# A change to a kernel

A Trainium2 kernel in raw Bass. Each change is traced through the code before it is run; then its result is given, and at the end why.

## The inputs

From the reference program:

~~~python
kernel_name = 'mk_decoder_postln_d1_seqx_r4_9b294b'
~~~

The reference program's inputs, by name, type and shape:

~~~text
x: float32 [4, 512, 256]
ctx_1024: float32 [4, 512, 256]
mask_Bx1x1xS2_ff0: float32 [4, 1, 1, 512]
L0_attn_Wq: float32 [256, 256]
L0_attn_bq: float32 [256]
L0_attn_Wk: float32 [256, 256]
L0_attn_bk: float32 [256]
L0_attn_Wv: float32 [256, 256]
L0_attn_bv: float32 [256]
L0_attn_Wg: float32 [256, 1]
L0_attn_bg: float32 [1]
L0_xattn_Wq: float32 [256, 256]
L0_xattn_bq: float32 [256]
L0_xattn_Wk: float32 [256, 256]
L0_xattn_bk: float32 [256]
L0_xattn_Wv: float32 [256, 256]
L0_xattn_bv: float32 [256]
L0_xattn_Wo: float32 [256, 256]
L0_xattn_bo: float32 [256]
L0_ffn_clip_x: float32 [1]
L0_ffn_clip_down: float32 [1]
L0_ffn_w_gate: float32 [704, 256]
L0_ffn_w_up: float32 [704, 256]
L0_ffn_w_down: float32 [256, 704]
~~~

## The kernel

This version passes the check below. Parts that the changes do not touch are left out, as marked.

~~~python
import math
from contextlib import ExitStack
import numpy as np
import concourse.bass as bass
from concourse import mybir
F32 = mybir.dt.float32
BF16 = mybir.dt.bfloat16
F16 = mybir.dt.float16
I32 = mybir.dt.int32
ALU = mybir.AluOpType
ACT = mybir.ActivationFunctionType
AX = mybir.AxisListType
P = 128
B, S, H = 4, 512, 256
NH, DH = 16, 16
I = 704
HC = H // P
CH = NH // HC
NT = S // P
GH = 4
NG = NH // GH
TG = GH * NT
VC = 32
IT = -(-I // P)
ISZ = [min(P, I - P * i) for i in range(IT)]
PARTS = 3
SPLIT_Q = (0, 1, 2, 0, 1, 0)
SPLIT_K = (0, 0, 0, 1, 1, 2)
SK = len(SPLIT_Q) * DH
SM = SK + PARTS * GH
SILUS = 4
RING = 4
MUL_KT = (0, 2)
DVE_LAG, ACT_LAG, POOL_LAG = 2, 0, 1
NP = 8
QMAX = 127.0
MAGIC = 12582912.0
LN_SHIFT = 43
EPS = 1e-5
LOW = -3.0e38
SCALE = 1.0 / math.sqrt(DH)
FT = B * S // P
TC = B * S // 512
STACK_DMAS = 2 * PARTS
class Step:
    def __init__(self, p1, shift, p2, norm, fetch, stacks):
        self.p1, self.shift, self.p2, self.norm, self.fetch, self.stacks = p1, shift, p2, norm, fetch, stacks
        self.items = [[] for _ in range(TG)]
# ... lines 49 to 77 left out
QUIET_SLOTS = (0, 1, 4, 5, 8, 9, 12, 13)
LONG_SLOTS = (1, 5, 9, 13)
def long_job(job):
    return job[0] in ("q", "k", "v", "wo") or job[0] == "gate" and job[2] == 0
def make_plan():
    groups = [("s", 0, g) for g in range(NG)]
    for b in range(1, B):
        groups += [("s", b, g) for g in range(NG)] + [("c", b - 1, g) for g in range(NG)]
    groups += [("c", B - 1, g) for g in range(NG)]
    steps = []
    def add(group=None, tasks=(), at=(), fetch=(), stacks=None):
        p1 = None if group is None else groups.index(group)
        last = steps[-1] if steps else None
        if stacks is None:
            stacks = [p1 + 1] if p1 is not None and p1 + 1 < len(groups) else []
        s = Step(p1, last and last.p1, last and last.shift, last and last.p2, list(fetch), list(stacks))
        if s.shift is not None:
            at = [(0, ("shift", s.shift, 0)), (0, ("shift", s.shift, 1)), (1, ("shift", s.shift, 2)),
                  (1, ("shift", s.shift, 3)), (5, ("m", s.shift)), (6, ("load_m", s.shift))] + list(at)
        if s.norm is not None:
            at = [(1, ("last_context", s.norm, 0)), (2, ("last_context", s.norm, 1)), (2, ("oT", s.norm)),
                  (4, ("norm", s.norm))] + list(at)
        for slot, job in at:
            s.items[slot].append(job)
        for lo, hi, task in tasks:
            jobs, after = expand(task), lo
            for k, job in enumerate(jobs):
                slot = max(after, min(hi, lo + k * (hi - lo + 1) // len(jobs)))
                if job[0] in BANK_JOBS:
                    near = [i for i in (LONG_SLOTS if long_job(job) else QUIET_SLOTS)
                            if slot <= i <= slot + 1 and not any(j[0] in BANK_JOBS for j in s.items[i])]
                    slot = near[0] if near else slot
                    after = min(slot + 1, TG - 1)
                s.items[slot].append(job)
        for slot in range(1, TG):
            if any(job[0] in BANK_JOBS for job in s.items[slot - 1]):
                continue
            s.items[slot - 1] += [("half", *job) for job in s.items[slot] if long_job(job)]
        steps.append(s)
    add(("s", 0, 0), stacks=[2, 3], fetch=[("xT", 1)],
# ... lines 118 to 152 left out
    add(tasks=[(8, 15, ("wo", B - 1)), (15, 15, ("ln2", B - 1))])
    return groups, steps
PEN_OPS = 7
PROLOGUE = [("gate", 0, 0), ("gates", 0), ("diagonals", 0)] \
    + [("q", "s", 0, 0), ("middle", "q", "s", 0, 0), ("low", "q", "s", 0, 0),
       ("k", "s", 0, 0), ("middle", "k", "s", 0, 0), ("low", "k", "s", 0, 0),
       ("gate", 0, 1), ("reach", 0),
       ("q", "s", 0, 1), ("middle", "q", "s", 0, 1), ("low", "q", "s", 0, 1),
       ("k", "s", 0, 1), ("middle", "k", "s", 0, 1), ("low", "k", "s", 0, 1)] \
    + expand(("pens", 0, range(NT))) + [("ln", 0), ("own_rows",)]
BANK_JOBS = ("q", "k", "v", "gate", "lpB", "x1T", "c2T", "wo", "wturn", "m", "norm")
def every_job(steps):
    return PROLOGUE + [job for s in steps for slot in s.items for job in slot]
def decoder_layer(nc, a, out):
    groups, steps = make_plan()
    every = every_job(steps)
    every_set = set(every)
    unit = {job: n for n, job in enumerate(j for j in every if j[0] in BANK_JOBS)}
    qk_at = {job: n for n, job in enumerate(j for j in every if j[0] in ("q", "k"))}
    def last_self(b):
        return groups.index(("s", b, NG - 1))
    def last_cross(b):
        return groups.index(("c", b, NG - 1))
    with ExitStack() as whole:
        def sem(name):
            return whole.enter_context(nc.semaphore(name))
        ps = whole.enter_context(nc.psum_tensor("ps", [P, 8, 512], F32))
        MAX_BANKS, EXP_BANKS, PV_BANK, SIDE_BANKS = (0, 1), (2, 3, 4), 5, (6, 7)
        parts_d = {(x, w): nc.dram_tensor(f"parts_{x}{w}", (B, HC, PARTS, DH, CH, S), BF16, kind="Internal").ap()
                   for x in "qk" for w in "sc"}
        def sb(name, shape, dt, ctx=whole):
            return ctx.enter_context(nc.sbuf_tensor(name, shape, dt))
        ident_f = sb("ident_f", [P, P], F32)
        ident_b = sb("ident_b", [P, P], BF16)
        ident_h = sb("ident_h", [P, P], F16)
        ones_f = sb("ones_f", [P, P], F32)
        x2 = sb("x2", [P, FT, H], F32)
        gateT = sb("gateT", [P, HC, I], BF16)
        upT = sb("upT", [P, HC, I], BF16)
        downT = sb("downT", [P, IT, H], BF16)
        w_scale = sb("w_scale", [P, 2 * IT + HC], F32)
        down_row = sb("down_row", [P, H], F32)
        amax = sb("amax", [P, IT + IT * TC // 2], F32)
        clips = sb("clips", [P, 2], F32)
        table_call = sb("table_call", [P, 2], F32)
        sig = sb("sig", [P, 2], F32)
        scal = sb("scal", [P, 9], F32)
        stats = sb("stats", [P, NT, 6], F32)
        mv = sb("mv", [P, 2, NT, 2], F32)
# ... lines 202 to 206 left out
        att = ExitStack()
        W = {n: sb("w_" + n, [P, HC, H], F32, att) for n in ("qs", "ks", "vs", "qc", "kc", "vc", "o")}
# ... lines 209 to 212 left out
        bias_o = sb("bias_o", [P, H], F32, att)
        dist = sb("dist", [P, 2 * S - P], I32, att)
        neg_abs = sb("neg_abs", [P, 2 * S - P], F32, att)
        mask_row0 = sb("mask_row0", [P, S], F32, att)
        mask_col = sb("mask_col", [P, B, NT], F32, att)
        QS = sb("QS", [P, RING, GH, S], BF16, att)
        KS = sb("KS", [P, RING, GH, S], BF16, att)
        xT = sb("xT", [P, 2, HC, S], F32, att)
        cT = sb("cT", [P, HC, S], F32, att)
        proj = sb("proj", [P, 2, S], F32, att)
        rest = sb("rest", [P, S], F32, att)
        parts = sb("parts", [P, 2, PARTS, S], BF16, att)
        z_row = sb("z_row", [P, S], F32, att)
        z_col = sb("z_col", [P, NT], F32, att)
        w_col = sb("w_col", [P, NT], F32, att)
        reach = sb("reach", [P, NT], F32, att)
        pen = sb("pen", [P, NT, S], F32, att)
        pen_a = sb("pen_a", [P, S], F32, att)
        pen_b = sb("pen_b", [P, S], F32, att)
        lp = sb("lp", [P, NT, S], F32, att)
        lpT_hi = sb("lpT_hi", [P, NT - len(MUL_KT), S], F16, att)
        lpT_lo = sb("lpT_lo", [P, NT - len(MUL_KT), S], F16, att)
        penT = sb("penT", [P, len(MUL_KT), S], F32, att)
        V = {w: sb("v_" + w, [P, NT, NH, VC], F32, att) for w in "sc"}
        probs = sb("probs", [P, NP, S], F32, att)
        unused = sb("unused", [P, 2, S], BF16, att)
        mx = sb("mx", [P, 2, NT, GH], F32, att)
        mrest = sb("mrest", [P, NT, GH], F32, att)
        mparts = sb("mparts", [P, NT, PARTS, GH], BF16, att)
        own_rows = sb("own_rows", [VC, GH], BF16, att)
        mT = sb("mT", [PARTS * GH, S], BF16, att)
        oT = sb("oT", [P, S], F32, att)
        rsum = sb("rsum", [P, NT, GH], F32, att)
        ctxt = {w: sb("ctx_" + w, [P, NT, H], F32, att) for w in "sc"}
        x1 = sb("x1", [P, 2, NT, H], F32, att)
        x1T = sb("x1T", [P, HC, S], F32, att)
        c2T = sb("c2T", [P, HC, S], F32, att)
        mask_rest = sb("mask_rest", [P, B - 1, S], F32, att)
        w_int = neg_abs[:, 0:IT * H // 2].bitcast(BF16).rearrange("p (a b) -> p a b", a=IT)
        w_diag = dist[:, 0:H].bitcast(F32).rearrange("p (c n) -> p c n", c=HC)
        w_raws = [t[:, :, :].rearrange("p a b -> p (a b)") for t in (pen, lp)] \
            + [V["s"][:, :, :, :].rearrange("p a b c -> p (a b c)")]
        w_raw = [r[:, 0:IT * H].rearrange("p (a b) -> p a b", a=IT) for r in w_raws[0:2]]
        att.close()
        ffn = ExitStack()
        h_all = sb("h_all", [P, IT, B * S], F32, ffn)
        h_int = sb("h_int", [P, IT, B * S], BF16, ffn)
        xq = sb("xq", [P, FT, H], BF16, ffn)
        xqT = sb("xqT", [P, HC, B * S], BF16, ffn)
        x_round = sb("x_round", [P, FT, H], F32, ffn)
        silu = sb("silu", [P, SILUS, 512], F32, ffn)
        ups = sb("ups", [P, 2, 512], F32, ffn)
        y = sb("y", [P, TC, NT, H], F32, ffn)
        f_scale = sb("f_scale", [P, 2 * IT], F32, ffn)
        out_row = sb("out_row", [P, H], F32, ffn)
        ffn.close()
        loaded = {n: sem("loaded_" + n) for n in ("gate", "qk", "v", "keys", "queries", "masks", "xT", "cT", "xres0", "xres1", "mask0", "mask1")}
        w_loaded = [sem(f"ffn_weight_loaded{n}") for n in range(3)]
        consts = sem("consts_made")
        biases = sem("biases_scaled")
        side_full = [sem("side_bank_full0"), sem("side_bank_full1")]
# ... lines 274 to 283 left out
        max_scores = sem("scores_for_max")
        max_done = sem("max_done")
        own_rows_made = sem("own_rows_made")
        shift_made = sem("shift_parts_made")
        shift_loaded = sem("shift_in_stack")
        exp_scores = sem("scores_for_exp")
        exp_done = sem("exp_done")
        pv_done = sem("context_products")
        o_copied = sem("context_copied")
# ... lines 293 to 332 left out
        def bank(u):
            return ps[:, SIDE_BANKS[u % 2], :]
        def bank_bf(u):
            return bank(u).bitcast(BF16)
        def before(eng, u):
            if u >= 2:
                eng.wait_ge(side_free[u % 2], u // 2)
        def full(eng, u):
            eng.wait_ge(side_full[u % 2], u // 2 + 1)
        def used(eng, *units):
            for bank_no in (0, 1):
                mine = [u // 2 + 1 for u in units if u % 2 == bank_no]
                if mine:
                    eng.wait_ge(side_free[bank_no], max(mine))
        def strip(t):
            return neg_abs[:, (NT - 1 - t) * P:(NT - 1 - t) * P + S]
        def norms_of(kind, b):
            return [unit[("norm", groups.index((kind, b, g)))] for g in range(NG)]
        log_kt = [kt for kt in range(NT) if kt not in MUL_KT]
        def logs(b, kt):
            return len(log_kt) * b + log_kt.index(kt) + 1
        def multiplied(n, kt):
            before_n = sum(k == "s" for k, _, _ in groups[:n])
            return GH * (len(MUL_KT) * before_n + MUL_KT.index(kt) + 1)
        slots = [(s, i) for s in steps for i in range(TG)]
        def slots_behind(lag):
            for k in range(len(slots) + lag):
                s, i = slots[k] if k < len(slots) else (None, None)
                before_s, before_i = slots[k - lag] if k >= lag else (None, None)
                yield s, i, before_s.items[before_i] if before_s else []
        def units_of(t):
            return [unit[job] for job in expand(t) if job in unit]
        def mask_row(b):
            return mask_rest[:, b - 1, :] if b else mask_row0[:, :]
        def by_pool(n):
            return n % 3 == 2
        def pools(n):
            return sum(by_pool(i) for i in range(n))
        def hidden(eng, n):
            if by_pool(n):
                eng.wait_ge(h_pool_made, pools(n + 1))
            else:
                eng.wait_ge(h_made, n + 1 - pools(n + 1))
        block = whole.enter_context(nc.Block())
        @block.sync
        def _(sp):
            def rows(w):
                return w.rearrange("(c p) n -> p c n", p=P)
# ... lines 381 to 386 left out
            def store_parts(jobs):
                for job in jobs:
                    if job[0] == "low":
                        what, kind, b, c = job[1:]
                        w = qk_at[job[1:]]
                        sp.wait_ge(parts_made[w % 2], w // 2 + 1)
                        sp.dma_start(parts_d[(what, kind)][b, c].rearrange("a d h n -> (d h) a n"),
                                     parts[:, w % 2, :, :]).then_inc(parts_stored[w % 2], 16)
            def load_stack(n):
# ... lines 396 to 399 left out
                if n >= RING:
                    sp.wait_ge(exp_scores, TG * (n - RING + 1))
                slot, h = n % RING, GH * (g % 2)
                q_rows = parts_d[("q", kind)][b, g // 2, :, :, h:h + GH, :].rearrange("a d h n -> (a d) h n")
                for lo, hi in ((0, 3), (3, 5), (5, 6)):
                    sp.dma_start(QS[lo * DH:hi * DH, slot, :, :], q_rows[0:(hi - lo) * DH, :, :])\
                        .then_inc(stack_loaded[slot], 16)
                for part, (lo, hi) in enumerate(((0, 3), (3, 5), (5, 6))):
                    k_rows = parts_d[("k", kind)][b, g // 2, part, :, h:h + GH, :]
                    sp.dma_start(KS[lo * DH:hi * DH, slot, :, :],
                                 k_rows.unsqueeze(0).broadcast_to((hi - lo, DH, GH, S)))\
                        .then_inc(stack_loaded[slot], 16)
            first = [job for job in PROLOGUE if job[-1] == 0]
            store_parts(first)
# ... lines 414 to 416 left out
            def load_weight(n):
                src = a[("w_gate", "w_up", "w_down")[n]]
                if n == 2:
                    for c in range(HC):
                        sp.dma_start(w_raws[2][:, c * I:(c + 1) * I], src[c * P:(c + 1) * P, :])\
                            .then_inc(w_loaded[n], 16)
                else:
                    sp.dma_start(w_raw[n][:, 0:IT - 1, :], rows(src[0:P * (IT - 1), :])).then_inc(w_loaded[n], 16)
                    sp.dma_start(w_raw[n][0:ISZ[-1], IT - 1, :], src[P * (IT - 1):I, :]).then_inc(w_loaded[n], 16)
            def fetch(what, b):
# ... lines 427 to 454 left out
                else:
# ... lines 456 to 459 left out
                    elif n == 1:
                        used(sp, *units_of(("lpB", B - 1)))
                        sp.wait_ge(max_done, TG * (last_self(B - 1) + 1))
                    else:
                        sp.wait_ge(pv_done, NT * (last_self(B - 1) + 1))
# ... lines 465 to 484 left out
        def _(pool):
            g = nc.gpsimd
            made = 0
            def const(ins):
                nonlocal made
                made += 1
                ins.then_inc(consts, 1)
                pool.wait_ge(consts, made)
# ... lines 493 to 509 left out
            def inverse_deviation():
                nonlocal norms
                norms += 1
                pool.wait_ge(var_made, norms)
                k = norms % 2
                link(g.tensor_scalar(rstd[:, k, :], mv[:, k, :, 1], EPS, None, ALU.add))
                g.tensor_tensor(rstd[:, k, :], rstd[:, k, :], minus_half[:, :], ALU.pow).then_inc(rstd_made, 1)
            def link(ins):
                nonlocal chain
                chain += 1
                ins.then_inc(pool_step, 1)
                pool.wait_ge(pool_step, chain)
            def multiply(n, i):
                T = TG * n + i
                kt = i // GH
                if groups[n][2] == 0 and i % GH == 0:
                    used(pool, unit[("lpB", groups[n][1], kt)])
                pool.wait_ge(exp_done, T + 1)
                g.tensor_tensor(probs[:, T % NP, :], probs[:, T % NP, :], penT[:, MUL_KT.index(kt), :], ALU.mult)\
                    .then_inc(pen_applied, 1)
            def do(job):
                if job[0] in ("q", "k"):
                    w = qk_at[job]
                    used(pool, unit[job])
                    if w:
                        pool.wait_ge(parts_made[(w - 1) % 2], (w - 1) // 2 + 1)
                    g.tensor_tensor(rest[:, :], proj[:, w % 2, :], parts[:, w % 2, 0, :], ALU.subtract)\
                        .then_inc(rest_made, 1)
                elif job[0] == "low":
                    w = qk_at[job[1:]]
                    pool.wait_ge(middle_made, w + 1)
                    g.tensor_tensor(parts[:, w % 2, 2, :], rest[:, :], parts[:, w % 2, 1, :], ALU.subtract)\
                        .then_inc(parts_made[w % 2], 1)
                elif job[0] in ("x1stats", "x2stats") and job[2] == NT - 1:
                    inverse_deviation()
                elif job[0] == "x1bias":
                    used(pool, *[unit[("x1T", job[1], c)] for c in range(HC)])
                    pool.wait_ge(loaded["queries"], 16 * 3)
                    rows = x1[:, job[1] % 2, :, :]
                    g.tensor_tensor(rows, rows, bias_o[:, :].unsqueeze(1).broadcast_to((P, NT, H)), ALU.add)\
                        .then_inc(x1_biased, 1)
            for job in PROLOGUE:
                do(job)
            for s, i, items in slots_behind(POOL_LAG):
                if s is not None and s.p2 is not None and groups[s.p2][0] == "s" and i // GH in MUL_KT:
                    multiply(s.p2, i)
                for job in items:
# ... lines 557 to 578 left out
        def _(act):
            s_ = nc.scalar
            def copy_out(dst, src, u):
                return s_.activation(dst, src, ACT.Copy).then_inc(side_free[u % 2], 1)
            def do(job):
                what, u = job[0], unit.get(job)
                if u is not None and what not in ("v", "wo", "norm") and job != ("wturn", 2, 2):
                    full(act, u)
                if what in ("q", "k"):
# ... lines 588 to 594 left out
                    for dst in (proj[:, w % 2, :], parts[:, w % 2, 0, :]):
                        ins = s_.activation(dst, bank(u), ACT.Identity, bias=bias_qk[:, col, c:c + 1],
                                            scale=SCALE if what == "q" else 1.0)
                    ins.then_inc(side_free[u % 2], 1)
                elif what == "middle":
                    w = qk_at[job[1:]]
                    act.wait_ge(rest_made, w + 1)
                    s_.activation(parts[:, w % 2, 1, :], rest[:, :], ACT.Copy).then_inc(middle_made, 1)
                elif what == "gate":
                    b, i = job[1:]
                    if b:
                        act.wait_ge(pen_made, b)
                    if i == 0:
                        s_.activation(z_col[:, :], bank(u)[:, 0:NT], ACT.Exp, bias=bg[:, :], scale=-1.0)\
                            .then_inc(side_free[u % 2], 1)
                    else:
                        copy_out(z_row[:, :], bank(u), u)
                elif what == "reach":
                    if job[1]:
                        act.wait_ge(pen_made, job[1])
                    act.wait_ge(gates_made, job[1] + 1)
                    s_.activation(reach[:, :], w_col[:, :], ACT.Exp, scale=math.log(S - 2.0)).then_inc(reach_exp, 1)
                elif what == "ln":
                    b = job[1]
                    act.wait_ge(pen_made, b + 1)
                    if b:
                        act.wait_ge(max_done, TG * (last_self(b - 1) + 1))
                        used(act, *units_of(("lpB", b - 1))[2:])
                    s_.activation(lp[:, :, :], pen[:, :, :], ACT.Ln, scale=2.0 ** LN_SHIFT).then_inc(lp_made, 1)
                elif what == "lpB":
                    b, kt = job[1:]
                    if b:
                        if kt in MUL_KT:
                            act.wait_ge(pen_applied, multiplied(last_self(b - 1), kt))
                        else:
                            act.wait_ge(exp_scores, TG * last_self(b - 1) + GH * (kt + 1))
                    if kt in MUL_KT:
                        s_.activation(penT[:, MUL_KT.index(kt), :], bank(u), ACT.Copy, scale=2.0 ** LN_SHIFT)\
                            .then_inc(side_free[u % 2], 1)
                    else:
                        s_.activation(lpT_hi[:, log_kt.index(kt), :], bank(u), ACT.Copy).then_inc(lp_hi_made, 1)
                elif what == "x1T":
                    copy_out(x1T[:, job[2], :], bank(u), u)
# ... lines 638 to 644 left out
                elif what == "load_m":
                    n = job[1]
                    used(act, unit[("m", n)])
                    act.dma_start(QS[SK:SM, n % RING, :, :], mT[:, :].unsqueeze(1).broadcast_to((PARTS * GH, GH, S)))\
                        .then_inc(shift_loaded, 16)
                elif what == "oT":
                    n = job[1]
                    act.wait_ge(pv_done, NT * (n + 1))
                    if n:
                        full(act, unit[("norm", n - 1)])
                    s_.activation(oT[:, :], ps[:, PV_BANK, :], ACT.Copy).then_inc(o_copied, 1)
                elif what == "wturn":
                    n, i = job[1:]
                    if n < 2:
                        copy_out((gateT, upT)[n][:, i, :], bank_bf(u)[:, 0:I], u)
                    elif i == 0:
                        copy_out(downT[:, 0:4, :].rearrange("p a b -> p (a b)"), bank_bf(u)[:, 0:4 * H], u)
                    elif i == 1:
                        s_.activation(downT[:, 4, :], bank_bf(u)[:, 0:H], ACT.Copy)
                        copy_out(downT[0:ISZ[5], 5, :], bank_bf(u)[0:ISZ[5], H:2 * H], u)
            def exponential(n, i):
                kind, b, g = groups[n]
                T = TG * n + i
                act.wait_ge(exp_scores, T + 1)
                if i % GH == 0 and T >= NP:
                    act.wait_ge(pv_done, (T - NP) // GH + 1)
                if kind == "c" and i == 0:
                    act.wait_ge(mask_col_made, 1)
                bias = mask_col[:, b, i // GH:i // GH + 1] if kind == "c" else 0.0
                s_.activation(probs[:, T % NP, :], ps[:, EXP_BANKS[T % 3], :], ACT.Exp, bias=bias)\
                    .then_inc(exp_done, 1)
            act.wait_ge(gate_ready, 1)
            for job in PROLOGUE:
                do(job)
            for s, i, items in slots_behind(ACT_LAG):
                if s is not None and s.p2 is not None:
                    exponential(s.p2, i)
                for job in items:
                    do(job)
            act.wait_ge(loaded["masks"], 16 * 2)
            s_.activation(sig[:, :], clips[:, :], ACT.Exp, scale=-1.0).then_inc(f_exp, 1)
            act.wait_ge(f_exp, 1)
            s_.activation(table_call[:, :], clips[:, :], ACT.Silu).then_inc(table_ready, 1)
            def take_x(c):
                act.wait_ge(xq_turned, c + 1)
                s_.activation(xqT[:, :, c * 512:(c + 1) * 512],
                              ps[:, 4 + c, :].bitcast(BF16).rearrange("p (c n) -> p c n", c=HC), ACT.Copy)\
                    .then_inc(xqT_made, 1)
            take_x(0)
            act.wait_ge(scales_made, 1)
            for n in range(IT * TC):
# ... lines 696 to 699 left out
                if n >= SILUS:
                    hidden(act, n - SILUS)
                s_.activation(silu[0:m, n % SILUS, :], ps[0:m, 2 * (n % 4), :], ACT.Silu, scale=f_scale[0:m, it:it + 1])\
                    .then_inc(silu_made, 1)
                if by_pool(n):
                    k = pools(n)
                    if k >= 2:
                        act.wait_ge(h_pool_made, k - 1)
                    s_.activation(ups[0:m, k % 2, :], ps[0:m, 2 * (n % 4) + 1, :], ACT.Copy,
                                  scale=f_scale[0:m, IT + it:IT + it + 1]).then_inc(up_made, 1)
            def integers(tc):
                cols = slice(tc * 512, (tc + 1) * 512)
                for i, (lo, hi) in enumerate(H_GROUPS):
                    m = ISZ[lo]
                    act.wait_ge(h_rounded, len(H_GROUPS) * (tc - 1) + i + 1)
                    s_.activation(h_int[0:m, lo:hi, cols], h_all[0:m, lo:hi, cols], ACT.Copy, bias=-MAGIC)\
                        .then_inc(h_ints, 1)
            for tc in range(1, TC):
                integers(tc)
            for tc in range(TC):
# ... lines 720 to 722 left out
                for t in range(NT):
                    ins = s_.activation(y[:, tc, t, :], y[:, tc, t, :], ACT.Identity,
                                        bias=shift_y[:, k, t:t + 1], scale=rstd[:, k, t:t + 1])
                ins.then_inc(y_made, 1)
        @block.vector
        def _(dve):
# ... lines 729 to 731 left out
            def leave(ins):
                nonlocal chain
                chain += 1
                ins.then_inc(dve_step, 1)
            def settle():
                nonlocal settled
                if settled < chain:
                    dve.wait_ge(dve_step, chain)
                    settled = chain
            def link(ins):
                leave(ins)
                settle()
            def shift_part(n, k):
                m = mx[:, n % 2, :, :]
                if k == 0:
                    leave(v.tensor_scalar(mparts[:, :, 0, :], m, -1.0, None, ALU.mult))
                elif k == 1:
                    leave(v.scalar_tensor_tensor(mrest[:, :, :], m, -1.0, mparts[:, :, 0, :], ALU.mult, ALU.subtract))
                elif k == 2:
                    leave(v.tensor_copy(mparts[:, :, 1, :], mrest[:, :, :]))
                else:
                    v.tensor_tensor(mparts[:, :, 2, :], mrest[:, :, :], mparts[:, :, 1, :], ALU.subtract)\
                        .then_inc(shift_made, 1)
            def row_max(n, i):
                kind, b, g = groups[n]
                j, t = i // NT, i % NT
                if kind == "s" and g == 0 and i == 0:
                    dve.wait_ge(lp_made, b + 1)
                dve.wait_ge(max_scores, TG * n + i + 1)
                v.tensor_tensor_reduce(out=unused[:, i % 2, :], in0=ps[:, MAX_BANKS[i % 2], :],
                                       in1=lp[:, t, :] if kind == "s" else mask_row(b),
                                       scale=1.0, scalar=LOW, op0=ALU.add, op1=ALU.max,
                                       accum_out=mx[:, n % 2, t, j:j + 1]).then_inc(max_done, 1)
            def normalise(n):
                kind, b, g = groups[n]
                u = unit[("norm", n)]
                full(dve, u)
                if n:
                    used(dve, unit[("norm", n - 1)])
                o = bank(u).rearrange("p (t j d) -> p t j d", t=NT, j=GH)
                link(v.reciprocal(rsum[:, :, :], o[:, :, :, DH]))
                v.tensor_tensor(
                    ctxt[kind][:, :, GH * DH * g:GH * DH * (g + 1)].rearrange("p t (j d) -> p t j d", j=GH),
                    o[:, :, :, 0:DH], rsum[:, :, :].unsqueeze(3).broadcast_to((P, NT, GH, DH)), ALU.mult)\
                    .then_inc(side_free[u % 2], 1)
            def statistics(src, t):
                ins = v.bn_stats(stats[:, t, :], src[:, t, :])
                if t == NT - 1:
                    link(ins)
                    k = (norms[0] + 1) % 2
                    norms[0] += 1
                    for i in range(NT):
                        ins = v.bn_aggr(mv[:, k, i, :], stats[:, i, :])
                    ins.then_inc(var_made, 1)
            def normal(dst, src, t, done):
                if t == 0:
                    dve.wait_ge(rstd_made, norms[0])
                k = norms[0] % 2
                ins = v.tensor_scalar(dst, src, mv[:, k, t, 0:1], rstd[:, k, t:t + 1], ALU.subtract, ALU.mult)
                if t == NT - 1:
                    ins.then_inc(done, 1)
            def round_to(dst, src, inverse):
                link(v.tensor_scalar(dst, src, inverse, -QMAX - 1.0, ALU.mult, ALU.max))
                return v.tensor_scalar(dst, dst, QMAX, MAGIC, ALU.min, ALU.add)
            def penalty(b, t, k):
                wi, zi, ri = w_col[:, t:t + 1], z_col[:, t:t + 1], reach[:, t:t + 1]
                if t == 0 and k == 0:
                    dve.wait_ge(reach_made, b + 1)
                    used(dve, unit[("gate", b, 1)])
# ... lines 801 to 830 left out
                                         apply_absolute_value=True))
                    v.tensor_scalar(scl[:, 0:IT - 1], scl[:, 0:IT - 1], 1.0 / QMAX, None, ALU.mult)
                    link(v.tensor_scalar(scl[0:m, IT - 1:IT], scl[0:m, IT - 1:IT], 1.0 / QMAX, None, ALU.mult))
                    v.reciprocal(w_inv[:, 0:IT - 1], scl[:, 0:IT - 1])
                    link(v.reciprocal(w_inv[0:m, IT - 1:IT], scl[0:m, IT - 1:IT]))
                else:
                    scl = w_scale[:, 2 * IT:2 * IT + HC]
                    link(v.tensor_reduce(scl, w_raws[2][:, 0:HC * I].rearrange("p (c n) -> p c n", c=HC), AX.X,
                                         ALU.max, apply_absolute_value=True))
                    link(v.tensor_scalar(scl, scl, 1.0 / QMAX, None, ALU.mult))
                    link(v.reciprocal(w_inv[:, 0:HC], scl))
            def round_weight(n, i):
                if n and i == 0:
                    for c in range(HC):
                        full(dve, unit[("wturn", n - 1, c)])
                if n < 2:
                    m = ISZ[i]
                    r, dst, inverse = w_raw[n][0:m, i, :], w_int[0:m, i, :], w_inv[0:m, i:i + 1]
                else:
                    cols = slice(i * I, (i + 1) * I)
                    r, dst, inverse = w_raws[2][:, cols], int_rows[:, cols], w_inv[:, i:i + 1]
                    v.tensor_scalar(w_diag[:, i, :], ident_f[:, :], w_scale[:, 2 * IT + i:2 * IT + i + 1], None,
                                    ALU.mult)
                link(round_to(r, r, inverse))
                ins = v.tensor_scalar(dst, r, -MAGIC, None, ALU.add)
                if i == (IT if n < 2 else HC) - 1:
                    ins.then_inc(w_quantised, 1)
            def do(job):
                what, u = job[0], unit.get(job)
                if what in ("shift", "pen", "x1stats", "gates", "diagonals"):
                    settle()
                if what == "gates":
                    used(dve, unit[("gate", job[1], 0)])
                    link(v.tensor_scalar(z_col[:, :], z_col[:, :], 1.0, None, ALU.add))
                    link(v.reciprocal(z_col[:, :], z_col[:, :]))
                    v.tensor_scalar(w_col[:, :], z_col[:, :], -1.0, 1.0, ALU.mult, ALU.add)\
                        .then_inc(gates_made, 1)
                elif what == "diagonals":
                    if job[1] == 0:
                        dve.wait_ge(consts, 7 + PARTS)
                    for t in range(NT):
                        ins = v.tensor_scalar(pen_a[:, t * P:(t + 1) * P], ident_f[:, :], z_col[:, t:t + 1], None,
                                              ALU.mult)
# ... lines 874 to 877 left out
                elif what == "own_rows":
                    dve.wait_ge(consts, 5 + PARTS)
                    v.tensor_copy(KS[SK:SK + VC, :, :, :].rearrange("p r j n -> p j r n"),
                                  own_rows[:, :].unsqueeze(2).unsqueeze(3).broadcast_to((VC, GH, RING, S)))\
                        .then_inc(own_rows_made, 1)
# ... lines 883 to 888 left out
                elif what == "shift":
                    n, k = job[1:]
                    if k == 0:
                        dve.wait_ge(max_done, TG * (n + 1))
                        if n:
                            full(dve, unit[("m", n - 1)])
# ... lines 895 to 910 left out
                elif what == "lpB":
# ... lines 912 to 915 left out
                    if b:
                        dve.wait_ge(exp_scores, TG * last_self(b - 1) + GH * (kt + 1))
                    k = log_kt.index(kt)
                    v.tensor_tensor(lpT_lo[:, k, :], bank(u), lpT_hi[:, k, :], ALU.subtract)\
# ... lines 920 to 965 left out
            dve.wait_ge(consts, 4)
            link(v.tensor_copy(neg_abs[:, :], dist[:, :]))
            link(v.scalar_tensor_tensor(neg_abs[:, :], neg_abs[:, :], -1.0, neg_abs[:, :], ALU.mult, ALU.min))
            dve.wait_ge(loaded["qk"], 16 * 3)
# ... lines 970 to 978 left out
            def whole_max(cols, which, dst):
                link(v.tensor_reduce(scal[:, 0:1], amax[:, cols], AX.X, ALU.max))
                v.tensor_copy(scal[:, 1:2], scal[:, 0:1]).then_inc(f_top, 1)
                dve.wait_ge(f_bank, 2 * which + 1)
                link(v.tensor_reduce(scal[0:1, 2:3], ps[0:1, 6, 0:P], AX.X, ALU.max))
                link(v.tensor_scalar(scal[0:1, 3:4], scal[0:1, 2:3], sig[0:1, which:which + 1], 1.0 / QMAX,
                                     ALU.mult, ALU.mult))
                v.tensor_copy(scal[0:1, 4:5], scal[0:1, 3:4]).then_inc(f_top, 1)
                dve.wait_ge(f_bank, 2 * which + 2)
                link(v.tensor_copy(scal[:, dst:dst + 1], ps[:, 7, 0:1]))
                link(v.reciprocal(scal[:, dst + 1:dst + 2], scal[:, dst:dst + 1]))
# ... lines 990 to 995 left out
            def quantise_x(c):
                rows = slice(c * NT, (c + 1) * NT)
                link(round_to(x_round[:, rows, :], x2[:, rows, :], scal[:, 6:7]))
                v.tensor_scalar(xq[:, rows, :], x_round[:, rows, :], -MAGIC, None, ALU.add).then_inc(xq_made, 1)
# ... lines 1000 to 1009 left out
            def hidden_max(k):
                it, tc, m = 2 * k // TC, 2 * k % TC, ISZ[2 * k // TC]
                hidden(dve, 2 * k)
                hidden(dve, 2 * k + 1)
                v.tensor_reduce(amax[0:m, IT + k:IT + k + 1], h_all[0:m, it, tc * 512:(tc + 2) * 512], AX.X, ALU.max,
                                apply_absolute_value=True).then_inc(h_maxima, 1)
# ... lines 1016 to 1028 left out
            def round_h(tc):
                for lo, hi in H_GROUPS:
                    rows, cols = ISZ[lo], slice(tc * 512, (tc + 1) * 512)
                    h, ints = h_all[0:rows, lo:hi, cols], h_int[0:rows, lo:hi, cols]
                    ins = v.tensor_scalar(h, h, scal[0:rows, 8:9], MAGIC, ALU.mult, ALU.add)
                    if tc:
                        ins.then_inc(h_rounded, 1)
                    else:
                        link(ins)
                        link(v.tensor_scalar(ints, h, -MAGIC, -QMAX - 1.0, ALU.add, ALU.max))
                        v.tensor_scalar(ints, ints, QMAX, None, ALU.min).then_inc(h_clipped, 1)
            def clip_h(tc):
                for i, (lo, hi) in enumerate(H_GROUPS):
                    ints = h_int[0:ISZ[lo], lo:hi, tc * 512:(tc + 1) * 512]
                    dve.wait_ge(h_ints, len(H_GROUPS) * (tc - 1) + i + 1)
                    v.tensor_scalar(ints, ints, -QMAX - 1.0, QMAX, ALU.max, ALU.min).then_inc(h_clipped, 1)
            round_h(0)
# ... lines 1046 to 1071 left out
        def _(pe):
            mm, tr = nc.tensor.matmul, nc.tensor.transpose
            def do(job):
                half = job[0] == "half"
# ... lines 1076 to 1078 left out
                halves = (0,) if half else (1,) if ("half", *job) in every_set else (0, 1)
                if u is not None and 0 in halves:
                    before(pe, u)
                if what in ("q", "k"):
                    kind, b, c = job[1:]
                    src = (x1T if what == "q" else cT) if kind == "c" else xT[:, b % 2, :, :]
                    if src is x1T:
                        used(pe, *[unit[("x1T", b, k)] for k in range(HC)])
                        pe.wait_ge(loaded["queries"], 16 * 3)
                    elif src is cT:
                        pe.wait_ge(loaded["cT"], 16 * (b + 1))
                        pe.wait_ge(loaded["keys"], 16 * 3)
                    elif not b:
                        pe.wait_ge(loaded["qk"], 16 * 3)
                    else:
                        pe.wait_ge(loaded["xT"], 16 * b)
                    for k in halves:
                        ins = mm(bank(u), W[what + kind][:, k, c * P:(c + 1) * P], src[:, k, :],
                                 start=k == 0, stop=k == HC - 1)
                    if not half:
                        ins.then_inc(side_full[u % 2], 1)
                elif what == "v":
# ... lines 1101 to 1104 left out
                elif what == "gate":
                    b, i = job[1:]
                    if b and i == 0:
                        pe.wait_ge(loaded["xT"], 16 * b)
                    if i == 0:
                        for t in [t for h in halves for t in range(h * NT // 2, (h + 1) * NT // 2)]:
                            for k in range(HC):
                                ins = mm(bank(u)[:, t:t + 1], xT[:, b % 2, k, t * P:(t + 1) * P], wg[:, k:k + 1],
                                         start=k == 0, stop=k == HC - 1)
                    else:
                        pe.wait_ge(diagonals_made, b + 1)
                        ins = mm(bank(u), ones_f[:, :], pen_a[:, :], start=True, stop=True)
                    if not half:
                        ins.then_inc(side_full[u % 2], 1)
                elif what == "lpB":
# ... lines 1120 to 1146 left out
                elif what == "wturn":
# ... lines 1148 to 1160 left out
                                         ints[:, c * I + it * P:c * I + it * P + ISZ[it]], ident_b[:, :])
                    else:
                        for c in range(HC):
                            ins = mm(bank(u)[:, c * P:(c + 1) * P], ones_f[:, :], w_diag[:, c, :],
                                     start=True, stop=True)
                    ins.then_inc(side_full[u % 2], 1)
            def turn(u, tiles):
                for i, x in enumerate(tiles):
                    ins = tr(bank(u)[:, i * P:(i + 1) * P], x, ident_f[:, :])
                ins.then_inc(side_full[u % 2], 1)
            def products(u, i, src, w, halves):
                for tt in halves:
                    for k in range(HC):
                        ins = mm(bank(u)[:, tt * H:(tt + 1) * H], src[:, k, (2 * i + tt) * P:(2 * i + tt + 1) * P],
                                 w[:, k, :], start=k == 0, stop=k == HC - 1)
                if 1 in halves:
                    ins.then_inc(side_full[u % 2], 1)
            def max_tile(n, i):
                j, t, slot = i // NT, i % NT, n % RING
                if i == 0:
                    pe.wait_ge(stack_loaded[slot], 16 * STACK_DMAS * (n // RING + 1))
                if TG * n + i >= 2:
                    pe.wait_ge(max_done, TG * n + i - 1)
                mm(ps[:, MAX_BANKS[i % 2], :], QS[0:SK, slot, j, t * P:(t + 1) * P], KS[0:SK, slot, j, :],
                   start=True, stop=True).then_inc(max_scores, 1)
            def exp_tile(n, i):
                kind, b, g = groups[n]
                kt, j, slot, T = i // GH, i % GH, n % RING, TG * n + i
                if i == 0:
                    pe.wait_ge(shift_loaded, 16 * (n + 1))
                    if n == 0:
                        pe.wait_ge(own_rows_made, 1)
                logged = kind == "s" and kt not in MUL_KT
                if logged and g == 0 and j == 0:
                    used(pe, unit[("lpB", b, kt)])
                if T >= 3:
                    pe.wait_ge(exp_done, T - 2)
                o = ps[:, EXP_BANKS[T % 3], :]
                ins = mm(o, KS[0:SM, slot, j, kt * P:(kt + 1) * P], QS[0:SM, slot, j, :],
                         start=True, stop=not logged)
                if logged:
                    k = log_kt.index(kt)
                    mm(o, ident_h[:, :], lpT_hi[:, k, :], start=False, stop=False)
                    ins = mm(o, ident_h[:, :], lpT_lo[:, k, :], start=False, stop=True)
                ins.then_inc(exp_scores, 1)
            def context(n, kt, half):
                kind, b, g = groups[n]
                q = slice(half * S // 2, (half + 1) * S // 2)
                if kt == 0 and half == 0:
                    if n:
                        pe.wait_ge(o_copied, n)
                used(pe, unit[("v", kind, b, kt // 2)])
                T = TG * n + GH * kt
                if kind == "s" and kt in MUL_KT:
                    pe.wait_ge(pen_applied, multiplied(n, kt))
                else:
                    pe.wait_ge(exp_done, T + GH)
                for j in range(GH):
                    ins = mm(ps[VC * j:VC * (j + 1), PV_BANK, q], V[kind][:, kt, GH * g + j, :],
                             probs[:, (T + j) % NP, q], start=kt == 0 and half == 0,
                             stop=kt == NT - 1 and half == 1)
                if half:
                    ins.then_inc(pv_done, 1)
            pe.wait_ge(loaded["gate"], 16 * 3)
            for job in PROLOGUE:
                do(job)
            pe.wait_ge(loaded["v"], 16 * 2)
            pe.wait_ge(consts, N_CONSTS)
            max_tile(0, 0)
            max_tile(0, 1)
            for s in steps:
                for i in range(TG):
                    if s.p1 is not None and TG * s.p1 + i + 2 < TG * len(groups):
                        max_tile(s.p1 + (i + 2) // TG, (i + 2) % TG)
                    if s.p2 is not None:
                        exp_tile(s.p2, i)
                        if i % GH >= 2 and i > GH:
                            context(s.p2, i // GH - 1, i % GH - 2)
                    for job in s.items[i]:
                        do(job)
            def move_max(which):
                pe.wait_ge(f_top, 2 * which + 1)
                tr(ps[0:1, 6, 0:P], scal[:, 1:2], ident_f[:, :]).then_inc(f_bank, 1)
                pe.wait_ge(f_top, 2 * which + 2)
                mm(ps[:, 7, 0:1], ones_f[0:1, :], scal[0:1, 4:5], start=True, stop=True).then_inc(f_bank, 1)
            move_max(0)
            def turn_x(n):
                pe.wait_ge(xq_made, n + 1)
                for c in range(HC):
                    for t in range(NT):
                        o = (c * NT + t) * P
                        ins = tr(ps[:, 4 + n, :].bitcast(BF16)[:, o:o + P], xq[:, n * NT + t, c * P:(c + 1) * P],
                                 ident_b[:, :])
                ins.then_inc(xq_turned, 1)
            turn_x(0)
            for n in range(IT * TC):
# ... lines 1257 to 1266 left out
                for z, w in enumerate((gateT, upT)):
                    for k in range(HC):
                        ins = mm(ps[0:m, 2 * (n % 4) + z, :], w[:, k, it * P:it * P + m],
                                 xqT[:, k, tc * 512:(tc + 1) * 512], start=k == 0, stop=k == HC - 1)
                ins.then_inc(gu_full, 1)
            move_max(1)
            for tc in range(TC):
                pe.wait_ge(h_clipped, len(H_GROUPS) * (tc + 1))
                for q in range(NT):
                    o = ps[:, 2 * tc + q // 2, (q % 2) * H:(q % 2 + 1) * H]
                    for it in range(IT):
                        m = ISZ[it]
                        col = (NT * tc + q) * P
                        ins = mm(o, h_int[0:m, it, col:col + P], downT[0:m, it, :], start=it == 0, stop=it == IT - 1)
                ins.then_inc(down_full, 1)
H_GROUPS = ((0, 3), (3, IT - 1), (IT - 1, IT))
N_CONSTS = 12 + PARTS
def kernel(**inputs):
# ... lines 1285 to 1290 left out
    def by_dim(w):
        return w.reshape(*w.shape[:-1], HC, CH, DH).swapaxes(-1, -2).reshape(w.shape)
    def on_rows(w):
        return np.broadcast_to(w, (P, w.shape[-1]))
    def by_partition(w):
        return w.reshape(-1, P).T
# ... lines 1297 to 1312 left out
    for name, v in arrays.items():
        v = np.ascontiguousarray(v)
        sent[f"in_{name}"] = v
        args[name] = nc.dram_tensor(f"in_{name}", v.shape, mybir.dt.from_np(v.dtype), kind="ExternalInput").ap()
    out = nc.dram_tensor("out", (B * S, H), F32, kind="ExternalOutput").ap()
# ... lines 1318 to 1321 left out
~~~

## The check

Each version is built for the chip and then run in the instruction-level simulator with its race detector on. The run must end, and the outputs must be finite and agree with the reference within bounds. A version can fail by a data race, a semaphore race, a deadlock, NaN or inf, wrong values, a read of memory that it has not written, or a refusal by the build. The simulator fills memory that was never written with NaN and refuses most reads of bytes that still belong to an earlier tile. The race detector takes semaphore waits and drains, with what follows from them, as order. Queue order serves between TensorE's matmuls and transposes, except in the row-tile case below; on another engine it does not order a compute instruction's write after an earlier compute instruction's read, whatever the distance. It also counts as data races, when nothing orders them, two engines on one PSUM bank and 32-partition quadrant, reads included; two matmuls from different row tiles of one tiling mode into one bank and quadrant; and two Pool instructions in which different Q7 cores both read or both write the same 16 partitions, the cores being counted from each operand's start partition. A wait on an engine's compute instruction covers its earlier compute instructions. Most reads of SBUF or PSUM bytes last written under another tensor's name are refused, padding included.

## Change 1, to the kernel above

~~~diff
--- before.py
+++ after.py
@@ -177,7 +177,8 @@
         def sem(name):
             return whole.enter_context(nc.semaphore(name))
         ps = whole.enter_context(nc.psum_tensor("ps", [P, 8, 512], F32))
-        MAX_BANKS, EXP_BANKS, PV_BANK, SIDE_BANKS = (0, 1), (2, 3, 4), 5, (6, 7)
+        MAX_BANKS, EXP_BANKS, PV_BANK, SIDE_BANKS = (0, 1, 2), (3, 4), 5, (6, 7)
+        AHEAD = len(MAX_BANKS)
         parts_d = {(x, w): nc.dram_tensor(f"parts_{x}{w}", (B, HC, PARTS, DH, CH, S), BF16, kind="Internal").ap()
                    for x in "qk" for w in "sc"}
         def sb(name, shape, dt, ctx=whole):
@@ -235,7 +236,6 @@
         penT = sb("penT", [P, len(MUL_KT), S], F32, att)
         V = {w: sb("v_" + w, [P, NT, NH, VC], F32, att) for w in "sc"}
         probs = sb("probs", [P, NP, S], F32, att)
-        unused = sb("unused", [P, 2, S], BF16, att)
         mx = sb("mx", [P, 2, NT, GH], F32, att)
         mrest = sb("mrest", [P, NT, GH], F32, att)
         mparts = sb("mparts", [P, NT, PARTS, GH], BF16, att)
@@ -249,6 +249,7 @@
         c2T = sb("c2T", [P, HC, S], F32, att)
         mask_rest = sb("mask_rest", [P, B - 1, S], F32, att)
         w_int = neg_abs[:, 0:IT * H // 2].bitcast(BF16).rearrange("p (a b) -> p a b", a=IT)
+        unused = dist[:, 0:AHEAD * S // 2].bitcast(BF16).rearrange("p (a n) -> p a n", a=AHEAD)
         w_diag = dist[:, 0:H].bitcast(F32).rearrange("p (c n) -> p c n", c=HC)
         w_raws = [t[:, :, :].rearrange("p a b -> p (a b)") for t in (pen, lp)] \
             + [V["s"][:, :, :, :].rearrange("p a b c -> p (a b c)")]
@@ -671,7 +672,7 @@
                 if kind == "c" and i == 0:
                     act.wait_ge(mask_col_made, 1)
                 bias = mask_col[:, b, i // GH:i // GH + 1] if kind == "c" else 0.0
-                s_.activation(probs[:, T % NP, :], ps[:, EXP_BANKS[T % 3], :], ACT.Exp, bias=bias)\
+                s_.activation(probs[:, T % NP, :], ps[:, EXP_BANKS[T % len(EXP_BANKS)], :], ACT.Exp, bias=bias)\
                     .then_inc(exp_done, 1)
             act.wait_ge(gate_ready, 1)
             for job in PROLOGUE:
@@ -758,7 +759,7 @@
                 if kind == "s" and g == 0 and i == 0:
                     dve.wait_ge(lp_made, b + 1)
                 dve.wait_ge(max_scores, TG * n + i + 1)
-                v.tensor_tensor_reduce(out=unused[:, i % 2, :], in0=ps[:, MAX_BANKS[i % 2], :],
+                v.tensor_tensor_reduce(out=unused[:, (TG * n + i) % AHEAD, :], in0=ps[:, MAX_BANKS[(TG * n + i) % AHEAD], :],
                                        in1=lp[:, t, :] if kind == "s" else mask_row(b),
                                        scale=1.0, scalar=LOW, op0=ALU.add, op1=ALU.max,
                                        accum_out=mx[:, n % 2, t, j:j + 1]).then_inc(max_done, 1)
@@ -849,6 +850,7 @@
                 else:
                     cols = slice(i * I, (i + 1) * I)
                     r, dst, inverse = w_raws[2][:, cols], int_rows[:, cols], w_inv[:, i:i + 1]
+                    dve.wait_ge(max_done, TG * len(groups))
                     v.tensor_scalar(w_diag[:, i, :], ident_f[:, :], w_scale[:, 2 * IT + i:2 * IT + i + 1], None,
                                     ALU.mult)
                 link(round_to(r, r, inverse))
@@ -1179,9 +1181,9 @@
                 j, t, slot = i // NT, i % NT, n % RING
                 if i == 0:
                     pe.wait_ge(stack_loaded[slot], 16 * STACK_DMAS * (n // RING + 1))
-                if TG * n + i >= 2:
-                    pe.wait_ge(max_done, TG * n + i - 1)
-                mm(ps[:, MAX_BANKS[i % 2], :], QS[0:SK, slot, j, t * P:(t + 1) * P], KS[0:SK, slot, j, :],
+                if TG * n + i >= AHEAD:
+                    pe.wait_ge(max_done, TG * n + i + 1 - AHEAD)
+                mm(ps[:, MAX_BANKS[(TG * n + i) % AHEAD], :], QS[0:SK, slot, j, t * P:(t + 1) * P], KS[0:SK, slot, j, :],
                    start=True, stop=True).then_inc(max_scores, 1)
             def exp_tile(n, i):
                 kind, b, g = groups[n]
@@ -1193,9 +1195,9 @@
                 logged = kind == "s" and kt not in MUL_KT
                 if logged and g == 0 and j == 0:
                     used(pe, unit[("lpB", b, kt)])
-                if T >= 3:
-                    pe.wait_ge(exp_done, T - 2)
-                o = ps[:, EXP_BANKS[T % 3], :]
+                if T >= len(EXP_BANKS):
+                    pe.wait_ge(exp_done, T + 1 - len(EXP_BANKS))
+                o = ps[:, EXP_BANKS[T % len(EXP_BANKS)], :]
                 ins = mm(o, KS[0:SM, slot, j, kt * P:(kt + 1) * P], QS[0:SM, slot, j, :],
                          start=True, stop=not logged)
                 if logged:
@@ -1226,12 +1228,12 @@
                 do(job)
             pe.wait_ge(loaded["v"], 16 * 2)
             pe.wait_ge(consts, N_CONSTS)
-            max_tile(0, 0)
-            max_tile(0, 1)
+            for i in range(AHEAD):
+                max_tile(0, i)
             for s in steps:
                 for i in range(TG):
-                    if s.p1 is not None and TG * s.p1 + i + 2 < TG * len(groups):
-                        max_tile(s.p1 + (i + 2) // TG, (i + 2) % TG)
+                    if s.p1 is not None and TG * s.p1 + i + AHEAD < TG * len(groups):
+                        max_tile(s.p1 + (i + AHEAD) // TG, (i + AHEAD) % TG)
                     if s.p2 is not None:
                         exp_tile(s.p2, i)
                         if i % GH >= 2 and i > GH:
~~~

### Trace

1. The hunks in order.
- Bank map: MAX_BANKS (0,1,2), EXP_BANKS (3,4), AHEAD = 3. Bank 2 changes owner.
- `unused` loses its own tensor (2 × 512 bf16, 2048 bytes). The att tensors from `mx` on move down by 2048.
- `unused` becomes a bf16 view of `dist`, three slots.
- `exponential` reads bank `T % 2` of EXP_BANKS.
- `row_max` indexes output and bank by `(TG*n+i) % 3`.
- `round_weight`, n = 2, gains `dve.wait_ge(max_done, TG * len(groups))`.
- `max_tile` waits `max_done` at T+1-3 and indexes its bank by T % 3.
- `exp_tile` waits `exp_done` at T+1-2, with two banks.
- The PE loop issues three max tiles first and then runs three ahead.

2. Max banks. Can a matmul overwrite scores still being read? T = 0, 1, 2 use banks 0, 1, 2 without a wait. T = 3 uses bank 0 and waits `max_done` >= 1, the reduction of T = 0. T = 16 uses bank 1 and waits 14, so T = 13 (bank 1) is read. T = 511 uses bank 1 and waits 509, so T = 508 (bank 1) is read. 16 is not a multiple of 3, but writer and reader both use TG*n+i, so they agree across groups.

3. Exp banks. T = 0 and 1 use banks 3 and 4. T = 2 waits `exp_done` >= 1 and takes bank 3; T = 511 waits 510, so T = 509 (bank 4) is read. A logged tile's three matmuls stay in one bank on TensorE, in order, and the increment is on the last. The max and exp sets are disjoint, so no other engine meets PE in a bank here.

4. View size. `dist` has 2*512-128 = 896 int32 per partition. The view takes 3*512//2 = 768 of them, 1536 bf16, which rearranges to 3 × 512. It fits, is 4-byte aligned and lies in SBUF at partition 0, as `lp` and `mask_row` do. The reduction's output dtype is unchanged, and no SBUF space is added.

5. Who uses `dist` before the first `unused` write? DVE waits `consts` >= 4 and runs `link(v.tensor_copy(neg_abs[:, :], dist[:, :]))`. The `link` waits for that read to complete before anything later on DVE. Every `row_max` comes after it. The printed penalty source, `strip(t)`, reads `neg_abs`. Pool's constant lines and most of `penalty` are left out, so another reader of `dist` there cannot be ruled out from the text, and none is printed.

6. Writes of `unused` against each other. Slot T%3 was last written by reduction T-3. Reduction T waits `max_scores` >= T+1. That matmul waited `max_done` >= T-2, which counts reduction T-3. The third slot therefore matches the third bank, and each rewrite is ordered through PE. The `mx` columns do not change, and `shift` still waits TG*(n+1).

7. `w_diag` occupies the first 1024 bytes of `dist`: all of slot 0. Could reductions and `w_diag` collide? The last writers of slot 0 are T = 510 and before. The new wait for 16*32 = 512 covers all of them, so the write-after-write is closed, as is any later corruption of `w_diag` before `wturn` 2,2 reads it. The name of the bytes stays `dist`.

8. Can that wait block DVE itself? `max_done` is incremented only by DVE's own `row_max`. The wait can be met only if every `row_max` precedes `round_weight(2, ...)` in DVE program order. Groups 28 to 31 are cross groups of b = 3, and group 31 is the last p1. The n = 2 load waits `pv_done` >= NT*24, that is group 23's context, reached when p1 = 25. By data alone, the rounding could sit in steps p1 = 26 to 30, which would hang. Those `add` calls are in the left-out part of `make_plan`. What is printed is that steps exist after p1 = 31, for its shift, its exp and its norm, where DVE has no reductions. The deciding placement is not visible, so the hang stays possible and unproven.

9. Does the longer lead deadlock PE? At slot i PE issues tile i+3 and waits `max_done` >= i+1. The old code issued i+2 and also waited i+1. The DVE dependence is identical. DVE's `row_max(i)` needs tile i, issued three slots before.

10. The stack wait moves. Tile (p1+1, 0) is now issued at slot 13 instead of 14, with `stack_loaded` for slot (p1+1)%4. Its load waits `exp_scores` >= TG*(n-3) for group n = p1+1, so exp groups up to p1-3 must be issued. The p2 of the current step is usually p1-2, so that is already done. The other condition is that the q and k parts of the group were stored by work before slot 13. A job exactly in slot 13 feeding the next group would now be a cycle. The schedule lines and `load_stack`'s first lines are left out. The stored parts of one c cover two head groups, so half the loads reuse parts already stored.

11. The tighter exp wait. PE slot i now needs exp i-2 instead of i-3. On ACT, exp i-2 precedes the items of slot i-2 and follows those of i-3. Those items depend, Pool and SP aside, on PE jobs at i-3 or before and on DVE items i-3, which precede `row_max(i)`, already required in step 9. The `pv_done` wait at T = 8 asks for 1: context kt = 0 finishes at slot 7, before exp tile 8. For T = 12 it asks 2, issued at slot 11. Likely no cycle in the printed lines.

12. Layout shift. ffn tensors total 136240 bytes from the att base: 49152 + 24576 + 8192 + 8192 + 16384 + 8192 + 4096 + 16384 + 48 + 1024. The att tensors before `probs` come to about 129 KB (129136 bytes) plus small unseen ones, and `probs` adds 16384, so the shifted tail begins past the ffn end. No new overlay arises there. `dist` itself lies under `h_all`, written after the x2 maxima, long after DVE's last reduction.

13. FFN banks. Gate/up matmuls take banks 0 to 7. They follow `xq_made`, a DVE increment after all reductions, and a wait on an engine's compute instruction covers its earlier compute instructions. Bank 2's last reader is thus covered as banks 0 and 1 were.

14. Weighing. Banks, slots, indices, sizes and semaphore counts agree at first, middle and last trips. The riskiest new access is the `unused` write over the bytes of `w_diag`, closed by `dve.wait_ge(max_done, TG * len(groups))`. The rival outcome is a hang, from that self-wait placed before the last `row_max` or from the stack wait at slot 13. Both rest on left-out schedule lines. The printed lines show no failure, so the forecast is a pass, with deadlock as the alternative.

Verdict before the run: it passes the check (chance of passing: 71 in 100).

### Result

The version passed the check. It also gave the right result on a Trainium2 chip.

## Why change 1 passed

A near version failed with a data race:

~~~text
RaceCondition: Single-core race (core 0)
WRITE(unused) without proper synchronization with prior op WRITE(unused) which is DVE instruction #43, but this WRITE is only synchronized with DVE instructions through #40.
Prior Instruction I-3041 : DVE TENSOR_TENSOR_REDUCE_ADD_MAX wait:S[scores_for_max]>=1 out=[dt.bfloat16@unused_set:[[1024, 128], [1, 512]], dt.float32@mx_set:[[32, 128], [1, 1]]] in=[dt.float32@ps_set:[[4096, 128], [1, 512]], dt.float32@lp_set:[[2048, 128], [1, 512]], -300000000000000000000000000000000000000, 1] isa_opcode=174 verify=True op_name=TENSOR_TENSOR_REDUCE_ADD_MAX rd1_en=True subdim=0 shape=CustomDveShape.TTSS imm2=0.0 row=1 perf_max=0 stateful=False 
[cut]
~~~

From that version to this one:

~~~diff
--- before.py
+++ after.py
@@ -237,5 +237,4 @@
         V = {w: sb("v_" + w, [P, NT, NH, VC], F32, att) for w in "sc"}
         probs = sb("probs", [P, NP, S], F32, att)
-        unused = sb("unused", [P, 2, S], BF16, att)
         mx = sb("mx", [P, 2, NT, GH], F32, att)
         mrest = sb("mrest", [P, NT, GH], F32, att)
@@ -251,4 +250,5 @@
         mask_rest = sb("mask_rest", [P, B - 1, S], F32, att)
         w_int = neg_abs[:, 0:IT * H // 2].bitcast(BF16).rearrange("p (a b) -> p a b", a=IT)
+        unused = dist[:, 0:AHEAD * S // 2].bitcast(BF16).rearrange("p (a n) -> p a n", a=AHEAD)
         w_diag = dist[:, 0:H].bitcast(F32).rearrange("p (c n) -> p c n", c=HC)
         w_raws = [t[:, :, :].rearrange("p a b -> p (a b)") for t in (pen, lp)] \
@@ -760,5 +760,5 @@
                     dve.wait_ge(lp_made, b + 1)
                 dve.wait_ge(max_scores, TG * n + i + 1)
-                v.tensor_tensor_reduce(out=unused[:, i % 2, :], in0=ps[:, MAX_BANKS[(TG * n + i) % AHEAD], :],
+                v.tensor_tensor_reduce(out=unused[:, (TG * n + i) % AHEAD, :], in0=ps[:, MAX_BANKS[(TG * n + i) % AHEAD], :],
                                        in1=lp[:, t, :] if kind == "s" else mask_row(b),
                                        scale=1.0, scalar=LOW, op0=ALU.add, op1=ALU.max,
@@ -851,4 +851,5 @@
                     cols = slice(i * I, (i + 1) * I)
                     r, dst, inverse = w_raws[2][:, cols], int_rows[:, cols], w_inv[:, i:i + 1]
+                    dve.wait_ge(max_done, TG * len(groups))
                     v.tensor_scalar(w_diag[:, i, :], ident_f[:, :], w_scale[:, 2 * IT + i:2 * IT + i + 1], None,
                                     ALU.mult)
~~~

The easiest place to break is the scratch output of `row_max`. Nothing reads it, yet its slot is rewritten, and the check takes waits and drains, not DVE queue order, as order.

Reduction T waits `max_scores` >= T+1. The matmul behind that count waited `max_done` >= T-2, so only reductions through T-3 are known finished. With `unused[:, (TG * n + i) % AHEAD, :]` and three slots, the previous writer of a slot is exactly T-3, which is covered.

The near version already ran three tiles ahead but kept `unused[:, i % 2, :]`. There T rewrites the slot of T-2. The message's prior write waits `scores_for_max` >= 1, so it is T = 0, and the row pitch of 1024 elements is the two-slot tensor. The later write is cut; likely it is T = 2, whose matmul has no `max_done` wait because 2 < `AHEAD`. The message says it is synchronized only through DVE #40, before #43. In the kernel before the change, two slots were safe because T's matmul waited `max_done` >= T-1, which covers T-2.

Moving `unused` into `dist` puts slot 0 on the 1024 bytes of `w_diag`. `dve.wait_ge(max_done, TG * len(groups))`, 512, orders the last reductions before `w_diag` is written. A version without that wait was not run.

The trace in hindsight. The forecast was right. Step 6 decided it, matching three slots to the three-tile lead; step 7 closed the overlap with `w_diag`.

Step 8 is false in one place: group 23's context "reached when p1 = 25". At p1 = 25 the printed loop issues only kt 0 to 2 of group 23, since `i // GH - 1` ends at 2. The last block belongs to `("last_context", s.norm, ...)`, slots 1 and 2 of the step with norm 23, which is p1 = 26.

Steps 8 and 10 left the self-wait and the earlier stack wait open because schedule lines are left out; the simulator pass and the separate chip run show that neither hangs. Steps 5 and 11 also leaned on unseen `penalty`, Pool or schedule lines, and the check met no fault there.

To carry over. When a pipeline is made one tile deeper, recount every buffer the consumer writes, write-only scratch included: its slot count and index must not reuse a slot sooner than the distance that the semaphore chain covers, unless a wait or an explicit drain orders the rewrite. If the scratch is also laid over another buffer, find the wait that separates its last write from that buffer's first.
